# A change to a kernel

A Trainium2 kernel in raw Bass for eight cores. Each change is traced through the code before it is run; then its result is given, and at the end why.

## The inputs

From the reference program:

~~~python
kernel_name = 'mk_cond_resid_d2_seqx_r4_aa43ab'
_drawn_inputs = setup_inputs
def setup_inputs(seed: int=0):
    np.random.seed(seed)
    _w = jnp.asarray
    def _rec_inputs():
        import jax
        import jax.numpy as jnp
        _rk = jax.random.key(seed)
        x = -0.000125 + 0.9999 * jax.random.normal(jax.random.fold_in(_rk, 1), (4, 512, 256), jnp.float32)
        _lenS = 512 - jax.random.randint(jax.random.fold_in(_rk, 7), (4,), 0, max(1, 512 // 4) + 1, jnp.int32)
        _lenS2 = 512 - jax.random.randint(jax.random.fold_in(_rk, 8), (4,), 0, max(1, 512 // 4) + 1, jnp.int32)
        cond_1024 = -0.00493535 + 1.00056 * jax.random.normal(jax.random.fold_in(_rk, 11), (4, 256), jnp.float32)
        return (x, cond_1024)
    x, cond_1024 = _rec_inputs()
    def _L0_cond_setup():
        import jax, jax.numpy as jnp
        import numpy as np
        N, T, D, H = (64, 128, 256, 256)
        key = jax.random.key(seed)
        k1, k2, k3, k4 = jax.random.split(key, 4)
        x = jax.random.normal(k1, (N, T, D), dtype=jnp.float32)
        h0 = jax.random.normal(k2, (N, H), dtype=jnp.float32)
        Wx = jax.random.normal(k3, (D, H), dtype=jnp.float32) / jnp.sqrt(jnp.float32(D))
        Wh = jax.random.normal(k4, (H, H), dtype=jnp.float32) / jnp.sqrt(jnp.float32(H))
        b = jnp.zeros((H,), dtype=jnp.float32)
        return {'x': x, 'h0': h0, 'Wx': Wx, 'Wh': Wh, 'b': b}
    _L0_cond_all = _L0_cond_setup()
    _L0_cond_in = {k: v for k, v in _L0_cond_all.items() if k in ('Wx', 'Wh', 'b')}
    del _L0_cond_all
    def _L1_cond_setup():
        import jax, jax.numpy as jnp
        import numpy as np
        LATENT = 256
        key = jax.random.key(seed)
        k1, k2, k3, k4 = jax.random.split(key, 4)
        B, T, D = (64, 128, LATENT)
        h_t = jax.random.normal(k1, (B, D), dtype=jnp.float32)
        z = jax.random.normal(k2, (B, T, D), dtype=jnp.float32)
        bound = 1.0 / np.sqrt(2 * D)
        W = jax.random.uniform(k3, (D, 2 * D), minval=-bound, maxval=bound, dtype=jnp.float32)
        b = jax.random.uniform(k4, (D,), minval=-bound, maxval=bound, dtype=jnp.float32)
        alpha = jnp.full((D,), 0.1, dtype=jnp.float32)
        return {'h_t': h_t, 'z': z, 'W': W, 'b': b, 'alpha': alpha}
    _L1_cond_all = _L1_cond_setup()
    _L1_cond_in = {k: v for k, v in _L1_cond_all.items() if k in ('W', 'b', 'alpha')}
    del _L1_cond_all
    return {'x': x, 'cond_1024': cond_1024, 'L0_cond_Wx': _L0_cond_in['Wx'], 'L0_cond_Wh': _L0_cond_in['Wh'], 'L0_cond_b': _L0_cond_in['b'], 'L1_cond_W': _L1_cond_in['W'], 'L1_cond_b': _L1_cond_in['b'], 'L1_cond_alpha': _L1_cond_in['alpha']}
def setup_inputs(seed=0):
    import zlib
    import numpy as np
    out = dict(_drawn_inputs(seed))
    spreads = {'L0_cond_b': (0.0, 0.1), 'L1_cond_alpha': (0.10000000149011612, 0.6)}
    factors = {'L1_cond_b': 22.538}
    for name, (base, spread) in spreads.items():
        noise = np.random.default_rng([zlib.crc32(name.encode()), seed]).standard_normal(out[name].shape)
        drawn = base * np.exp(spread * noise) if base else spread * noise
        out[name] = jnp.asarray(drawn.astype(out[name].dtype))
    for name, factor in factors.items():
        out[name] = (out[name] * factor).astype(out[name].dtype)
    return out
~~~

## The kernel

This version passes the check below. Parts that the changes do not touch are left out, as marked.

~~~python
import numpy as np
import concourse.bass as bass
from concourse import mybir
from contextlib import ExitStack
BATCH, TIME, D = 4, 512, 256
CORES = 8
P = 128
TILE = 64
NC = D // P
CHUNKS = 64
STEPS = TIME // CHUNKS
AHEAD = 3
LAG = 2
FULL = 4
SWEEPS = 5
STEPS1 = STEPS * SWEEPS
LAST = STEPS1 - STEPS
BEGUN = FULL + LAG - 1
SLOPE_STEPS = 6
VECTORS = 4 * NC
AGREE = 2.0 ** -17
STORE_ENDS = 2, 4, 6, 7, 8
BANK = 512
FILL = 384
DMA_INC = 16
LOADS = (("vectors", "x5", "x6", "wx0"), ("x7", "wx1"), ("x0", "wh0", "wh1"), ("x1", "x2", "x3", "x4"), ("w1z0", "w1z1"), ("w1h0", "w1h1"))
def width(piece):
    return VECTORS if piece == "vectors" else NC * CHUNKS if piece[0] == "x" else NC * P
def two_recurrences(nc, loads, out):
    fp32 = mybir.dt.float32
    ALU = mybir.AluOpType
    ACT = mybir.ActivationFunctionType
    ctx = ExitStack()
    with ctx:
        def sb(name, shape, dtype=fp32):
            return ctx.enter_context(nc.sbuf_tensor(name, shape, dtype))
        def pb(name, banks=1):
            return ctx.enter_context(nc.psum_tensor(name, [P, BANK] if banks == 1 else [P, banks, BANK], fp32))
        def sem(name):
            return ctx.enter_context(nc.semaphore(name))
# ... lines 41 to 47 left out
        def halves_of(piece):
            return pieces[piece].rearrange("p (c r) -> p c r", c=NC)
        x_cols = [halves_of(f"x{k}") for k in range(STEPS)]
        wx_sb, wh_sb, w1z_sb, w1h_sb = ([halves_of(f"{name}{o}") for o in range(NC)] for name in ("wx", "wh", "w1z", "w1h"))
        bias0_cols, bias1_cols, alpha_cols, cond_cols = (pieces["vectors"][:, i * NC:(i + 1) * NC] for i in range(4))
# ... lines 53 to 55 left out
        leak = sb("leak", [P, NC])
        leak_steps = sb("leak_steps", [P, NC])
        xw = sb("xw", [P, STEPS, NC, CHUNKS])
        h0 = [sb(f"h0_{i}", [P, NC, CHUNKS + 1]) for i in range(2)]
        h1 = [sb(f"h1_{i}", [P, NC, CHUNKS]) for i in range(2)]
        early1 = [sb(f"early1_{i}", [P, NC, CHUNKS]) for i in range(FULL)]
# ... lines 62 to 67 left out
        gate = sb("gate", [P, 2, NC, CHUNKS])
        gated = sb("gated", [P, 2, NC, CHUNKS])
        squares = sb("squares", [P, 2, NC, CHUNKS])
        slopes = sb("slopes", [P, NC, CHUNKS])
        early_squares = [sb(f"early_squares_{u}", [P, NC, CHUNKS]) for u in range(FULL)]
        partly = sb("partly", [P, NC, CHUNKS])
        sloped = sb("sloped", [P, NC, CHUNKS])
        moves = sb("moves", [P, NC, CHUNKS])
# ... lines 76 to 80 left out
        acc0 = [pb(f"acc0_{i}") for i in range(2)]
        acc1 = [pb(f"acc1_{i}", NC) for i in range(2)]
        mixed = pb("mixed", NC)
        count = mixed[:, 1, :]
        def state0(t):
            return h0[t % 2][:, :, 1:CHUNKS + 1] if t % STEPS == STEPS - 1 else h0[t % 2][:, :, 0:CHUNKS]
        def state1(u):
            if u < FULL - 1:
                return early1[u + 1]
            return ends1 if u % STEPS == STEPS - 1 else h1[u % 2]
        def starts1(u):
            return early1[0] if u < STEPS else before1
        def square_place(u):
            return early_squares[u + 1][:, :, :] if u < FULL - 1 else squares[:, u % 2]
        def sum0(t):
            return acc0[t % 2][:, 0:NC * CHUNKS]
        x_banks = {6: acc0[0], 7: acc0[1], 0: acc1[1][:, 0, :], 1: acc1[1][:, 1, :], 2: acc1[0][:, 0, :], 3: acc1[1][:, 0, :], 4: acc1[0][:, 0, :]}
        def x_product(k):
            if k == 5:
                return mixed[:, :, 0:CHUNKS]
            return x_banks[k][:, 0:NC * CHUNKS].rearrange("p (o r) -> p o r", o=NC)
        loaded = [sem(f"part_{i}_loaded") for i in range(len(LOADS))]
        idle_ready = sem("idle_ready")
        cleared = sem("cleared")
        begun = sem("begun")
        leak_made = sem("leak_made")
        x_multiplied = sem("x_multiplied")
        xw_ready = sem("xw_ready")
        half0_ready = sem("half0_ready")
        fed0 = sem("fed0")
        h0_fed = sem("h0_fed")
        h0_known = sem("h0_known")
        summed0 = sem("summed0")
        z_ready = sem("z_ready")
        summed_z = sem("summed_z")
        summed1 = sem("summed1")
        gate_ready = sem("gate_ready")
        gated_ready = sem("gated_ready")
        mixed_ready = sem("mixed_ready")
        h1_ready = sem("h1_ready")
        h1_known = sem("h1_known")
        h1_last = sem("h1_last")
        squared = sem("squared")
        early_squared = sem("early_squared")
        bias1_spread = sem("bias1_spread")
        slope_steps = sem("slope_steps")
        early_slopes = sem("early_slopes")
        z_kept = sem("z_kept")
        z_copied = sem("z_copied")
        out_added = sem("out_added")
# ... lines 131 to 140 left out
        def if_again(engine):
            return engine.If(engine.value_load(again[0:1, 0:1]) != 0)
        def gates(u):
            return NC * (u + 2)
        def states1(u):
            return NC * (u - FULL + 2)
        def known0(t):
            return t - BEGUN + 1
        @block.sync
        def _(sp):
            for i in range(len(LOADS)):
                sp.dma_start(parts[i][:, :], loads[i]).then_inc(loaded[i], DMA_INC)
            for begin, end in zip((0,) + STORE_ENDS, STORE_ENDS):
                sp.wait_ge(out_added, end)
                sp.dma_start(out[:, begin:end], out_cols[:, begin:end]).then_inc(stored, DMA_INC)
            sp.wait_ge(told, 1)
            with if_again(sp):
                sp.sem_inc(sp_knows, 1)
                sp.wait_ge(finished, 1)
                sp.dma_start(out, out_cols[:, :, :, :]).then_inc(stored, DMA_INC)
                sp.wait_ge(stored, (len(STORE_ENDS) + 1) * DMA_INC)
            sp.wait_ge(stored, len(STORE_ENDS) * DMA_INC)
        @block.gpsimd
        def _(pool):
            pool.memset(ones[:, :], 1.0).then_inc(cleared, 1)
            def add_z(u):
                nc.gpsimd.tensor_tensor(z[u % 2][:, :, :], x_cols[u % STEPS], state0(u), ALU.add).then_inc(z_ready, 1)
            def next_starts():
                nc.gpsimd.tensor_copy(before1[:, :, 1:CHUNKS], ends1[:, :, 0:CHUNKS - 1])
                nc.gpsimd.tensor_copy(h1[1][:, :, 0], cond_cols)
                nc.gpsimd.tensor_copy(h1[1][:, :, 1:CHUNKS], ends1[:, :, 0:CHUNKS - 1]).then_inc(h1_ready, NC)
            def keep_starts0():
                return nc.gpsimd.tensor_copy(before0[:, :, :], h0[1][:, :, 0:CHUNKS])
            pool.wait_ge(told, 1)
            with if_again(pool):
                pool.wait_ge(sp_knows, 1)
                pool.wait_ge(h0_known, known0(STEPS1 - 2 + LAG))
                pool.sem_inc(h0_known, -known0(STEPS1 - 2 + LAG))
                pool.sem_inc(h1_last, -NC * SWEEPS)
                keep_starts0().then_inc(act_told, 1)
                pool.wait_ge(h0_known, 1)
                pool.sem_inc(h0_known, -1)
                pool.wait_ge(seeded1, 1)
                add_z(STEPS1 + 1)
                next_starts()
                pool.wait_ge(stored, len(STORE_ENDS) * DMA_INC)
                with pool.Fori(0, CHUNKS):
                    with if_again(pool):
                        for u in range(STEPS):
                            pool.wait_ge(h0_known, u + 1)
                            nc.gpsimd.tensor_tensor(out_cols[:, u, :, :], z[u % 2][:, :, :], (ends1 if u == STEPS - 1 else h1[u % 2])[:, :, :], ALU.add).then_inc(z_copied, 1)
                            if u == STEPS - 3:
                                nc.gpsimd.tensor_tensor(apart[:, 0], before0[:, :, 1:CHUNKS], h0[1][:, :, 1:CHUNKS], ALU.subtract).then_inc(checked, 1)
                                pool.wait_ge(checked, 1)
                                keep_starts0()
                            pool.wait_ge(z_copied, u + 1)
                            add_z(u + 2)
                        nc.gpsimd.tensor_tensor(apart[:, 1], before1[:, :, 1:CHUNKS], ends1[:, :, 0:CHUNKS - 1], ALU.subtract).then_inc(checked, 1)
                        pool.sem_inc(h0_known, -STEPS)
                        pool.sem_inc(z_copied, -STEPS)
                        pool.sem_inc(h1_last, -NC)
                        pool.wait_ge(pool_told, 1)
                        pool.sem_inc(pool_told, -1)
                        next_starts()
                pool.sem_inc(finished, 1)
        @block.tensor
        def _(pe):
            def product(out, rows, w, c, o, start=False):
                for j in range(P // TILE):
                    last = nc.tensor.matmul(out[TILE * j:TILE * (j + 1)], w[o][:, c, TILE * j:TILE * (j + 1)], rows,
                                            start=start, stop=False, skip_group_check=True)
                return last
            def whole_product(out, rows, w, c, o):
                return nc.tensor.matmul(out, w[o][:, c, :], rows, start=False, stop=False, skip_group_check=True)
            def multiply_x_half(k, o, start):
                for c in range(NC):
                    last = product(x_product(k)[:, o, :], x_cols[k][:, c, :], wx_sb, c, o, start=c == 0 and start)
                return last
            def multiply_x(k):
                multiply_x_half(k, 0, True)
                multiply_x_half(k, 1, False).then_inc(x_multiplied, 1)
            def recur0(t, halves=None, multiply=product):
                for c in range(NC):
                    if halves is not None:
                        pe.wait_ge(half0_ready, halves + c + 1)
                    for o in range(NC):
                        done = multiply(sum0(t)[:, o * CHUNKS:(o + 1) * CHUNKS], h0[(t - 1) % 2][:, c, 0:CHUNKS], wh_sb, c, o)
                    done.then_inc(summed0, 1)
            def multiply_z(u, alone=False, multiply=product):
                for o in range(NC):
                    for c in range(NC):
                        if alone:
                            done = multiply(acc1[u % 2][:, o, 0:CHUNKS], z[u % 2][:, c, :], w1z_sb, c, o, start=c == 0)
                        else:
                            done = multiply(acc1[u % 2][:, o, 0:CHUNKS], z[u % 2][:, c, :], w1z_sb, c, o)
                    if alone:
                        done.then_inc(summed_z, 1)
            def recur1(u, halves, multiply=product):
                for c in range(NC):
                    pe.wait_ge(h1_ready, halves + c + 1)
                    for o in range(NC):
                        done = multiply(acc1[u % 2][:, o, 0:CHUNKS], h1[(u - 1) % 2][:, c, :], w1h_sb, c, o)
                        if c == NC - 1:
                            done.then_inc(summed1, 1)
            def full_step(u, fed, multiplied, states, multiply=product):
                recur1(u, states, multiply)
                pe.wait_ge(h0_fed, fed)
                recur0(u + LAG, None, multiply)
                pe.wait_ge(z_ready, multiplied)
                multiply_z(u + 1, False, multiply)
            def full_steps(steps, multiply=product):
                for i in range(steps):
                    full_step(i, i + 1, i + 1, NC * i, multiply)
                pe.sem_inc(h0_fed, -steps)
                pe.sem_inc(z_ready, -steps)
                pe.sem_inc(h1_ready, -NC * steps)
            def count_agreed():
                pe.wait_ge(compared, 2)
                for layer in range(2):
                    done = nc.tensor.matmul(count[0:1, 0:1], agreed[:, layer:layer + 1], ones[:, :], start=layer == 0, stop=layer == 1)
                done.then_inc(counted, 1)
                pe.sem_inc(compared, -2)
            def fill(bank):
                nc.tensor.matmul(bank[:, 0:FILL], idle[:, 0:P], idle[:, :], start=True, stop=True, skip_group_check=True)
# ... lines 265 to 272 left out
                fill(acc1[1][:, o, :])
            fill(acc1[0][:, 0, :])
            pe.wait_ge(loaded[0], DMA_INC)
            multiply_x_half(6, 0, True)
            multiply_x_half(5, 0, True).then_inc(x_multiplied, 1)
            pe.wait_ge(loaded[1], DMA_INC)
            multiply_x_half(6, 1, False).then_inc(x_multiplied, 1)
            multiply_x_half(5, 1, True).then_inc(x_multiplied, 1)
            multiply_x(7)
            pe.wait_ge(loaded[2], DMA_INC)
            pe.wait_ge(fed0, 1)
            recur0(-2, 0)
            multiply_x(0)
            pe.wait_ge(fed0, 2)
            recur0(-1, NC)
            pe.wait_ge(loaded[3], DMA_INC)
            multiply_x(1)
            pe.wait_ge(h0_fed, 1)
            recur0(0)
            multiply_x(2)
            pe.wait_ge(loaded[4], DMA_INC)
            pe.wait_ge(loaded[5], DMA_INC)
            for t in range(1, BEGUN + 1):
                if t in (3, 4):
                    pe.wait_ge(xw_ready, t + 4)
                pe.wait_ge(z_ready, t)
                multiply_z(t - 2, alone=True)
                if t in (2, 3):
                    pe.wait_ge(gate_ready, gates(t - 3))
                    multiply_x(t + 1)
                pe.wait_ge(h0_fed, t + 1)
                recur0(t)
            pe.wait_ge(z_ready, FULL + 2)
            multiply_z(FULL)
            for u in range(FULL, STEPS1):
                full_step(u, u + LAG + 1, u + 3, NC * (u - FULL))
            count_agreed()
            pe.wait_ge(told, 1)
            with if_again(pe):
                pe.sem_inc(h0_fed, -(STEPS1 + LAG))
                pe.sem_inc(z_ready, -(STEPS1 + 2))
                pe.sem_inc(h1_ready, -NC * (STEPS1 - FULL))
                with pe.Fori(0, CHUNKS):
                    with if_again(pe):
# ... lines 317 to 322 left out
        def _(act):
            def seed0(t):
                return nc.scalar.activation(sum0(t), xw[:, t % STEPS, :, :].rearrange("p c r -> p (c r)"), ACT.Copy)
            def step0(t, n):
                if t % STEPS == STEPS - 1:
                    nc.scalar.activation(h0[t % 2][:, :, 0], cond_cols, ACT.Copy)
                act.wait_ge(summed0, n)
                return nc.scalar.activation(state0(t), sum0(t).rearrange("p (c r) -> p c r", c=NC), ACT.Tanh)
            def step0_halves(t, sums):
                for c in range(NC):
                    if t == -AHEAD:
                        act.wait_ge(x_multiplied, 1 + 2 * c)
                        tanh = nc.scalar.activation(state0(t)[:, c, :], sums[c], ACT.Tanh, bias=bias0_cols[:, c:c + 1])
                    else:
                        act.wait_ge(summed0, NC * (t + AHEAD))
                        tanh = nc.scalar.activation(state0(t)[:, c, :], sums[c], ACT.Tanh)
                    if t < -1:
                        tanh.then_inc(half0_ready, 1)
                    elif c == NC - 1:
                        tanh.then_inc(h0_fed, 1)
            def open_gate(u, c, biased=False):
                sums = acc1[u % 2][:, c, 0:CHUNKS]
                if biased:
                    opened = nc.scalar.activation(gate[:, u % 2, c, :], sums, ACT.Sigmoid, bias=bias1_cols[:, c:c + 1])
                else:
                    opened = nc.scalar.activation(gate[:, u % 2, c, :], sums, ACT.Sigmoid)
                opened.then_inc(gate_ready, 1)
            def square(u):
                if u == -1:
                    to, state = early_squares[0][:, :, 0:CHUNKS - 1], early1[0][:, :, 1:CHUNKS]
                else:
                    to, state = square_place(u), state1(u)[:, :, :]
                nc.scalar.activation(to, state, ACT.Square).then_inc(early_squared if u < FULL - 1 else squared, 1)
            def early_tanh1(u):
                for c in range(NC):
                    act.wait_ge(mixed_ready, gates(u - 1) + c + 1)
                    if u == -1:
                        tanh = nc.scalar.activation(early1[0][:, c, 1:CHUNKS], mixed[:, c, 0:CHUNKS - 1], ACT.Tanh)
                    else:
                        tanh = nc.scalar.activation(state1(u)[:, c, :], mixed[:, c, 0:CHUNKS], ACT.Tanh)
                    tanh.then_inc(h1_ready if u == FULL - 1 else h1_known, 1)
            def seed1(u):
                nc.scalar.activation(acc1[u % 2][:, :, 0:CHUNKS], bias1[:, :, :], ACT.Copy)
            act.wait_ge(cleared, 1)
            nc.scalar.activation(begun_signal[:, :], ones[:, :], ACT.Sigmoid)
            act.wait_ge(loaded[0], DMA_INC)
            step0_halves(-3, [mixed[:, c, 0:CHUNKS] for c in range(NC)])
            act.wait_ge(xw_ready, 1)
            seed0(-2).then_inc(fed0, 1)
            act.wait_ge(xw_ready, 3)
            seed0(-1).then_inc(fed0, 1)
            step0_halves(-2, [sum0(-2)[:, c * CHUNKS:(c + 1) * CHUNKS] for c in range(NC)])
            act.wait_ge(half0_ready, 2 * NC)
            nc.scalar.activation(h0[1][:, :, 0], cond_cols, ACT.Copy)
            act.wait_ge(xw_ready, 4)
            seed0(0)
            step0_halves(-1, [sum0(-1)[:, c * CHUNKS:(c + 1) * CHUNKS] for c in range(NC)])
            act.wait_ge(h0_fed, 1)
            act.wait_ge(xw_ready, 5)
            seed0(1)
            for t in range(BEGUN):
                step0(t, NC * (t + AHEAD)).then_inc(h0_fed, 1)
                for c in range(NC):
                    act.wait_ge(summed_z, NC * t + c + 1)
                    open_gate(t - 1, c, biased=True)
                if t >= 1:
                    early_tanh1(t - 2)
                if t < BEGUN - 1:
                    act.wait_ge(h0_fed, t + 2)
                    if t < 3:
                        act.wait_ge(xw_ready, 6 + t)
                    seed0(t + 2)
            act.wait_ge(bias1_spread, 1)
            act.wait_ge(gate_ready, gates(FULL - 1))
            seed1(FULL + 1)
            step0(BEGUN, NC * (BEGUN + AHEAD)).then_inc(h0_known, 1)
            early_tanh1(FULL - 1)
            seed0(BEGUN + 1).then_inc(h0_fed, 1)
            square(-1)
            square(0)
            act.wait_ge(h1_ready, states1(FULL - 1))
            square(FULL - 1)
            for u in range(FULL, STEPS1):
                j = u % STEPS
                for c in range(NC):
                    act.wait_ge(summed1, NC * (u - FULL) + c + 1)
                    open_gate(u, c)
                if u < FULL + 2:
                    square(u - FULL + 1)
                if u >= LAST:
                    nc.scalar.activation(out_cols[:, j, :, :], z[u % 2][:, :, :], ACT.Copy).then_inc(z_kept, 1)
                if u < STEPS1 - 1:
                    act.wait_ge(gate_ready, gates(u))
                    seed1(u + 2)
                for c in range(NC):
                    act.wait_ge(mixed_ready, gates(u - 1) + c + 1)
                    nc.scalar.activation(state1(u)[:, c, :], mixed[:, c, 0:CHUNKS], ACT.Tanh).then_inc(h1_last if j == STEPS - 1 else h1_ready, 1)
                if u < STEPS1 - 1:
                    step0(u + LAG, NC * (u + LAG + AHEAD)).then_inc(h0_known, 1)
                    seed0(u + LAG + 1).then_inc(h0_fed, 1)
                if u < LAST - 1:
                    if j == STEPS - 1:
# ... lines 425 to 429 left out
            with if_again(act):
# ... lines 431 to 433 left out
                act.sem_inc(act_told, -1)
                step0(STEPS1 - 1 + LAG, NC * (STEPS1 - 1 + LAG + AHEAD)).then_inc(h0_known, 1)
                seed0(STEPS1 + LAG).then_inc(h0_fed, 1)
                act.sem_inc(summed0, -NC * (STEPS1 + LAG - 1 + AHEAD))
                with act.Fori(0, CHUNKS):
                    with if_again(act):
                        for u in range(STEPS):
# ... lines 441 to 443 left out
                            for c in range(NC):
                                act.wait_ge(mixed_ready, NC * u + c + 1)
                                nc.scalar.activation(state1(STEPS + u)[:, c, :], mixed[:, c, 0:CHUNKS], ACT.Tanh).then_inc(h1_last if u == STEPS - 1 else h1_ready, 1)
                            step0(u + LAG, NC * (u + 1)).then_inc(h0_known, 1)
                            seed0(u + LAG + 1).then_inc(h0_fed, 1)
                        act.sem_inc(summed1, -NC * STEPS)
                        act.sem_inc(mixed_ready, -NC * STEPS)
# ... lines 451 to 454 left out
        def _(dve):
            def add_bias0(k, n):
                dve.wait_ge(x_multiplied, n)
                nc.vector.tensor_tensor(xw[:, k, :, :], x_product(k), bias0_cols.unsqueeze(2).broadcast_to([P, NC, CHUNKS]), ALU.add).then_inc(xw_ready, 1)
            def seed1(u):
                return nc.vector.tensor_copy(acc1[u % 2][:, :, 0:CHUNKS], bias1_cols.unsqueeze(2).broadcast_to([P, NC, CHUNKS]))
            def add_z(u):
                nc.vector.tensor_tensor(z[u % 2][:, :, :], x_cols[u % STEPS], state0(u), ALU.add).then_inc(z_ready, 1)
            def open_half(u, c, gates_done):
                dve.wait_ge(gate_ready, gates_done + c + 1)
                nc.vector.tensor_tensor(gated[:, u % 2, c, :], gate[:, u % 2, c, :], z[u % 2][:, c, :], ALU.mult).then_inc(gated_ready, 1)
            def mix_half(u, c, n, before=None):
                dve.wait_ge(gated_ready, NC * n + c + 1)
                if before is None:
                    step = nc.vector.tensor_tensor(mixed[:, c, 0:CHUNKS], leaked[:, c, :], gated[:, u % 2, c, :], ALU.add)
                else:
                    step = nc.vector.scalar_tensor_tensor(mixed[:, c, 0:CHUNKS], before[:, c, :], leak[:, c:c + 1], gated[:, u % 2, c, :], ALU.mult, ALU.add)
                step.then_inc(mixed_ready, 1)
            def mix(u):
                for c in range(NC):
                    open_half(u, c, gates(u - 1))
                for c in range(NC):
                    mix_half(u, c, u)
            def add_slope(factor):
                if factor < FULL:
                    dve.wait_ge(early_squared, factor + 1)
                elif factor % STEPS != STEPS - 1:
                    dve.wait_ge(squared, factor - FULL + 1)
                so_far = leak_steps[:, :].unsqueeze(2).broadcast_to([P, NC, CHUNKS - 1]) if factor % STEPS == 0 else slopes[:, :, 1:CHUNKS]
                return nc.vector.scalar_tensor_tensor(slopes[:, :, 1:CHUNKS], square_place(factor - 1)[:, :, 0:CHUNKS - 1], 1.0, so_far, ALU.subtract, ALU.mult)
            def multiply_leak(u):
                nc.vector.tensor_tensor(leaked[:, :, :], h1[(u - 1) % 2][:, :, :], leak[:, :].unsqueeze(2).broadcast_to([P, NC, CHUNKS]), ALU.mult)
            def keep_starts1():
                nc.vector.tensor_copy(before1[:, :, :], h1[1][:, :, :])
            def keep_starts0():
                nc.vector.tensor_copy(before0[:, :, :], h0[1][:, :, 0:CHUNKS])
            def slope_starts(u):
                done = (u // STEPS) * SLOPE_STEPS
                dve.wait_ge(slope_steps, done + 1)
                nc.vector.tensor_tensor(partly[:, :, 1:CHUNKS], slopes[:, :, 1:CHUNKS], starts1(u)[:, :, 0:CHUNKS - 1], ALU.mult).then_inc(slope_steps, 1)
            def finish_slope_starts(u):
                dve.wait_ge(squared, u - FULL + 1)
                dve.wait_ge(slope_steps, (u // STEPS) * SLOPE_STEPS + 2)
                nc.vector.scalar_tensor_tensor(sloped[:, :, 1:CHUNKS], square_place(u - 1)[:, :, 0:CHUNKS - 1], 1.0, partly[:, :, 1:CHUNKS], ALU.subtract, ALU.mult)\
                    .then_inc(slope_steps, 1)
            def next_starts1(u):
                done = (u // STEPS) * SLOPE_STEPS
                dve.wait_ge(slope_steps, done + 3)
                add_slope(u).then_inc(slope_steps, 1)
                for c in range(NC):
                    dve.wait_ge(h1_last, (u // STEPS) * NC + c + 1)
                    nc.vector.tensor_tensor(moves[:, c, 1:CHUNKS], ends1[:, c, 0:CHUNKS - 1], sloped[:, c, 1:CHUNKS], ALU.subtract).then_inc(slope_steps, 1)
                for c in range(NC):
                    dve.wait_ge(slope_steps, done + 5 + c)
                    nc.vector.tensor_tensor_scan(h1[1][:, c, :], slopes[:, c, :], moves[:, c, :], 0.0, ALU.mult, ALU.add).then_inc(h1_ready, 1)
            def difference(layer):
                started, ended = (before0[:, :, 1:CHUNKS], h0[1][:, :, 1:CHUNKS]) if layer == 0 else (before1[:, :, 1:CHUNKS], ends1[:, :, 0:CHUNKS - 1])
                nc.vector.tensor_tensor(apart[:, layer], started, ended, ALU.subtract).then_inc(checked, 1)
            def find_farthest(layer):
                dve.wait_ge(checked, 2 * layer + 1)
                nc.vector.tensor_reduce(farthest[:, layer:layer + 1], apart[:, layer], mybir.AxisListType.XY, ALU.max, apply_absolute_value=True).then_inc(checked, 1)
            def count_small(layer):
                dve.wait_ge(checked, 2 * layer + 2)
                nc.vector.tensor_scalar(agreed[:, layer:layer + 1], farthest[:, layer:layer + 1], AGREE, 1.0, ALU.is_le, ALU.mult).then_inc(compared, 1)
            def judge():
                dve.wait_ge(counted, 1)
                return nc.vector.tensor_scalar(again[:, :], count[0:1, 0:1], float(2 * P), 1.0, ALU.not_equal, ALU.mult)
            nc.vector.memset(idle[:, :], 0.0).then_inc(idle_ready, 1)
            nc.vector.memset(slopes[:, :, :], 0.0)
            dve.wait_ge(loaded[0], DMA_INC)
            nc.vector.tensor_copy(moves[:, :, 0], cond_cols)
            nc.vector.tensor_copy(early1[0][:, :, 0], cond_cols)
            nc.vector.tensor_scalar(leak[:, :], alpha_cols, -1.0, 1.0, ALU.mult, ALU.add).then_inc(leak_made, 1)
            nc.vector.tensor_copy(bias1[:, :, :], bias1_cols.unsqueeze(2).broadcast_to([P, NC, CHUNKS])).then_inc(bias1_spread, 1)
            add_bias0(6, 2)
            dve.wait_ge(half0_ready, NC)
            add_bias0(5, 3)
            add_bias0(7, 4)
            add_bias0(0, 5)
            add_bias0(1, 6)
            dve.wait_ge(h0_fed, 1)
            add_z(-1)
            add_bias0(2, 7)
            dve.wait_ge(h0_fed, 2)
            add_z(0)
            dve.wait_ge(leak_made, 1)
            nc.vector.tensor_scalar(leak_steps[:, :], leak[:, :], 0.0, 1.0, ALU.max, ALU.min).then_inc(leak_made, 1)
            for c in range(NC):
                dve.wait_ge(gate_ready, c + 1)
                nc.vector.tensor_tensor(mixed[:, c, 0:CHUNKS], gate[:, 1, c, :], z[1][:, c, :], ALU.mult).then_inc(mixed_ready, 1)
            for u in range(STEPS1):
                j = u % STEPS
                if u < FULL:
                    if u < STEPS.bit_length() - 1:
                        dve.wait_ge(leak_made, 2 + u)
                        nc.vector.tensor_tensor(leak_steps[:, :], leak_steps[:, :], leak_steps[:, :], ALU.mult).then_inc(leak_made, 1)
                    if u == 0:
                        dve.wait_ge(mixed_ready, NC)
                    dve.wait_ge(h0_fed, u + 3)
                    add_z(u + 1)
                    if u < 2:
                        add_bias0(u + 3, u + STEPS)
                    for c in range(NC):
                        open_half(u, c, gates(u - 1))
                    for c in range(NC):
                        dve.wait_ge(h1_known, NC * u + c + 1)
                        mix_half(u, c, u, early1[u])
                    if u == FULL - 2:
                        seed1(FULL)
                else:
# ... lines 565 to 569 left out
                if u == FULL - 1:
                    dve.wait_ge(h1_ready, states1(u))
                    multiply_leak(u + 1)
                    dve.wait_ge(h0_known, known0(u + 2))
                    add_z(u + 2)
                    add_slope(0).then_inc(early_slopes, 1)
                    dve.wait_ge(early_slopes, 1)
                    add_slope(1).then_inc(early_slopes, 1)
                elif u >= FULL and u < STEPS1 - 1:
                    if u < FULL + 2:
                        dve.wait_ge(early_slopes, u - FULL + 2)
                        add_slope(u - FULL + 2).then_inc(early_slopes, 1)
                        dve.wait_ge(early_slopes, u - FULL + 3)
                    if u < LAST and j == STEPS - 2:
                        add_slope(u).then_inc(slope_steps, 1)
                        slope_starts(u + 1)
                    elif u < LAST and j < STEPS - 1:
# ... lines 587 to 615 left out
            dve.wait_ge(told, 1)
            with if_again(dve):
                dve.sem_inc(gate_ready, -gates(STEPS1 - 1))
                dve.sem_inc(gated_ready, -NC * STEPS1)
                dve.sem_inc(checked, -4)
                dve.sem_inc(counted, -1)
                seed1(STEPS1 + 1).then_inc(seeded1, 1)
                with dve.Fori(0, CHUNKS):
                    with if_again(dve):
# ... lines 625 to 633 left out
                        dve.wait_ge(checked, 2)
                        nc.vector.tensor_reduce(farthest[:, :], apart[:, :], mybir.AxisListType.XY, ALU.max, apply_absolute_value=True).then_inc(checked, 1)
                        dve.wait_ge(checked, 3)
                        nc.vector.tensor_scalar(agreed[:, :], farthest[:, :], AGREE, 1.0, ALU.is_le, ALU.mult).then_inc(compared, 2)
                        judge().then_inc(checked, 1)
                        dve.wait_ge(checked, 4)
# ... lines 640 to 644 left out
def build_program(nc):
    loads = [nc.dram_tensor(f"part_{i}_dram", [P, sum(width(name) for name in names)], mybir.dt.float32, kind="ExternalInput").ap() for i, names in enumerate(LOADS)]
    out = nc.dram_tensor("out_dram", [P, STEPS, NC, CHUNKS], mybir.dt.float32, kind="ExternalOutput").ap()
    two_recurrences(nc, loads, out)
    return nc
# ... lines 650 to 652 left out
    def units(a):
        return np.ascontiguousarray(np.moveaxis(np.asarray(a).reshape(NC, P, -1), 0, 1))
    def cols(b):
        return units(b)[:, :, 0]
# ... lines 657 to 661 left out
    vectors = [cols(L0_cond_b), cols(L1_cond_b), cols(L1_cond_alpha)]
    xs, conds = np.asarray(x), np.asarray(cond_1024)
    maps = []
    for core in range(CORES):
# ... lines 666 to 674 left out
~~~

## The check

Each version is built for the chip and then run in the instruction-level simulator with its race detector on. The run must end, and the outputs must be finite and agree with the reference within bounds. A version can fail by a data race, a semaphore race, a deadlock, NaN or inf, wrong values, a read of memory that it has not written, or a refusal by the build. The simulator fills memory that was never written with NaN and refuses most reads of bytes that still belong to an earlier tile. The race detector takes semaphore waits and drains, with what follows from them, as order. Queue order serves between TensorE's matmuls and transposes, except in the row-tile case below; on another engine it does not order a compute instruction's write after an earlier compute instruction's read, whatever the distance. It also counts as data races, when nothing orders them, two engines on one PSUM bank and 32-partition quadrant, reads included; two matmuls from different row tiles of one tiling mode into one bank and quadrant; and two Pool instructions in which different Q7 cores both read or both write the same 16 partitions, the cores being counted from each operand's start partition. A wait on an engine's compute instruction covers its earlier compute instructions. Most reads of SBUF or PSUM bytes last written under another tensor's name are refused, padding included.

## Change 1, to the kernel above

~~~diff
--- before.py
+++ after.py
@@ -9,21 +9,23 @@
 NC = D // P
 CHUNKS = 64
 STEPS = TIME // CHUNKS
-AHEAD = 3
+AHEAD = 2
 LAG = 2
-FULL = 4
+EARLY = 1
+FULL = 6
 SWEEPS = 5
 STEPS1 = STEPS * SWEEPS
 LAST = STEPS1 - STEPS
 BEGUN = FULL + LAG - 1
 SLOPE_STEPS = 6
+POOL_SLOPES = FULL - 2
 VECTORS = 4 * NC
 AGREE = 2.0 ** -17
 STORE_ENDS = 2, 4, 6, 7, 8
 BANK = 512
 FILL = 384
 DMA_INC = 16
-LOADS = (("vectors", "x5", "x6", "wx0"), ("x7", "wx1"), ("x0", "wh0", "wh1"), ("x1", "x2", "x3", "x4"), ("w1z0", "w1z1"), ("w1h0", "w1h1"))
+LOADS = (("vectors", "x6", "wx0", "wx1"), ("x7", "x0", "x1", "wh0", "wh1"), ("x2", "w1z0", "w1z1"), ("x3", "x4", "x5"), ("w1h0", "w1h1"))
 def width(piece):
     return VECTORS if piece == "vectors" else NC * CHUNKS if piece[0] == "x" else NC * P
 def two_recurrences(nc, loads, out):
@@ -69,7 +71,9 @@
         gated = sb("gated", [P, 2, NC, CHUNKS])
         squares = sb("squares", [P, 2, NC, CHUNKS])
         slopes = sb("slopes", [P, NC, CHUNKS])
-        early_squares = [sb(f"early_squares_{u}", [P, NC, CHUNKS]) for u in range(FULL)]
+        early_squares = [sb(f"early_squares_{i}", [P, NC, CHUNKS]) for i in range(2)]
+        pool_squares = sb("pool_squares", [P, NC, CHUNKS - 1])
+        pool_slopes = sb("pool_slopes", [P, NC, CHUNKS - 1])
         partly = sb("partly", [P, NC, CHUNKS])
         sloped = sb("sloped", [P, NC, CHUNKS])
         moves = sb("moves", [P, NC, CHUNKS])
@@ -91,13 +95,11 @@
         def starts1(u):
             return early1[0] if u < STEPS else before1
         def square_place(u):
-            return early_squares[u + 1][:, :, :] if u < FULL - 1 else squares[:, u % 2]
+            return early_squares[u % 2][:, :, :] if u < FULL - 1 else squares[:, u % 2]
         def sum0(t):
             return acc0[t % 2][:, 0:NC * CHUNKS]
-        x_banks = {6: acc0[0], 7: acc0[1], 0: acc1[1][:, 0, :], 1: acc1[1][:, 1, :], 2: acc1[0][:, 0, :], 3: acc1[1][:, 0, :], 4: acc1[0][:, 0, :]}
+        x_banks = {6: acc0[0], 7: acc0[1], 0: mixed[:, 0, :], 1: mixed[:, 1, :], 2: acc1[1][:, 0, :], 3: acc1[0][:, 0, :], 4: acc1[1][:, 0, :], 5: acc1[0][:, 0, :]}
         def x_product(k):
-            if k == 5:
-                return mixed[:, :, 0:CHUNKS]
             return x_banks[k][:, 0:NC * CHUNKS].rearrange("p (o r) -> p o r", o=NC)
         loaded = [sem(f"part_{i}_loaded") for i in range(len(LOADS))]
         idle_ready = sem("idle_ready")
@@ -124,6 +126,7 @@
         early_squared = sem("early_squared")
         bias1_spread = sem("bias1_spread")
         slope_steps = sem("slope_steps")
+        pool_steps = sem("pool_steps")
         early_slopes = sem("early_slopes")
         z_kept = sem("z_kept")
         z_copied = sem("z_copied")
@@ -141,7 +144,9 @@
         def if_again(engine):
             return engine.If(engine.value_load(again[0:1, 0:1]) != 0)
         def gates(u):
-            return NC * (u + 2)
+            return NC * (u + EARLY + 1)
+        def summed(u):
+            return u + EARLY + 1
         def states1(u):
             return NC * (u - FULL + 2)
         def known0(t):
@@ -171,6 +176,23 @@
                 nc.gpsimd.tensor_copy(h1[1][:, :, 1:CHUNKS], ends1[:, :, 0:CHUNKS - 1]).then_inc(h1_ready, NC)
             def keep_starts0():
                 return nc.gpsimd.tensor_copy(before0[:, :, :], h0[1][:, :, 0:CHUNKS])
+            def multiply_slope(factor):
+                state = early1[0][:, :, 1:CHUNKS] if factor == 0 else early1[factor][:, :, 0:CHUNKS - 1]
+                so_far = leak_steps[:, :].unsqueeze(2).broadcast_to([P, NC, CHUNKS - 1]) if factor == 0 else slopes[:, :, 1:CHUNKS]
+                pool.wait_ge(h1_known, NC * (factor + EARLY))
+                nc.gpsimd.tensor_tensor(pool_squares[:, :, :], state, state, ALU.mult).then_inc(pool_steps, 1)
+                pool.wait_ge(pool_steps, 3 * factor + 1)
+                nc.gpsimd.tensor_tensor(pool_slopes[:, :, :], pool_squares[:, :, :], so_far, ALU.mult).then_inc(pool_steps, 1)
+                pool.wait_ge(pool_steps, 3 * factor + 2)
+                last = nc.gpsimd.tensor_tensor(slopes[:, :, 1:CHUNKS], pool_slopes[:, :, :], so_far, ALU.subtract)
+                if factor < POOL_SLOPES - 1:
+                    last.then_inc(pool_steps, 1)
+                    pool.wait_ge(pool_steps, 3 * factor + 3)
+                else:
+                    last.then_inc(early_slopes, 1)
+            pool.wait_ge(leak_made, STEPS.bit_length() + 1)
+            for factor in range(POOL_SLOPES):
+                multiply_slope(factor)
             pool.wait_ge(told, 1)
             with if_again(pool):
                 pool.wait_ge(sp_knows, 1)
@@ -273,44 +295,40 @@
                 fill(acc1[1][:, o, :])
             fill(acc1[0][:, 0, :])
             pe.wait_ge(loaded[0], DMA_INC)
-            multiply_x_half(6, 0, True)
-            multiply_x_half(5, 0, True).then_inc(x_multiplied, 1)
+            multiply_x_half(6, 0, True).then_inc(x_multiplied, 1)
+            multiply_x_half(6, 1, False).then_inc(x_multiplied, 1)
             pe.wait_ge(loaded[1], DMA_INC)
-            multiply_x_half(6, 1, False).then_inc(x_multiplied, 1)
-            multiply_x_half(5, 1, True).then_inc(x_multiplied, 1)
             multiply_x(7)
+            multiply_x(0)
+            pe.wait_ge(fed0, 1)
+            recur0(-1, 0)
+            multiply_x(1)
             pe.wait_ge(loaded[2], DMA_INC)
-            pe.wait_ge(fed0, 1)
-            recur0(-2, 0)
-            multiply_x(0)
-            pe.wait_ge(fed0, 2)
-            recur0(-1, NC)
-            pe.wait_ge(loaded[3], DMA_INC)
-            multiply_x(1)
+            multiply_x(2)
             pe.wait_ge(h0_fed, 1)
             recur0(0)
-            multiply_x(2)
-            pe.wait_ge(loaded[4], DMA_INC)
-            pe.wait_ge(loaded[5], DMA_INC)
+            pe.wait_ge(loaded[3], DMA_INC)
             for t in range(1, BEGUN + 1):
-                if t in (3, 4):
+                if t <= 4:
                     pe.wait_ge(xw_ready, t + 4)
-                pe.wait_ge(z_ready, t)
+                pe.wait_ge(z_ready, summed(t - 2))
                 multiply_z(t - 2, alone=True)
-                if t in (2, 3):
-                    pe.wait_ge(gate_ready, gates(t - 3))
-                    multiply_x(t + 1)
+                if t <= 3:
+                    if t > 1:
+                        pe.wait_ge(gate_ready, gates(t - 3))
+                    multiply_x(t + 2)
                 pe.wait_ge(h0_fed, t + 1)
                 recur0(t)
-            pe.wait_ge(z_ready, FULL + 2)
+            pe.wait_ge(loaded[4], DMA_INC)
+            pe.wait_ge(z_ready, summed(FULL))
             multiply_z(FULL)
             for u in range(FULL, STEPS1):
-                full_step(u, u + LAG + 1, u + 3, NC * (u - FULL))
+                full_step(u, u + LAG + 1, summed(u + 1), NC * (u - FULL))
             count_agreed()
             pe.wait_ge(told, 1)
             with if_again(pe):
                 pe.sem_inc(h0_fed, -(STEPS1 + LAG))
-                pe.sem_inc(z_ready, -(STEPS1 + 2))
+                pe.sem_inc(z_ready, -summed(STEPS1))
                 pe.sem_inc(h1_ready, -NC * (STEPS1 - FULL))
                 with pe.Fori(0, CHUNKS):
                     with if_again(pe):
@@ -328,18 +346,15 @@
                     nc.scalar.activation(h0[t % 2][:, :, 0], cond_cols, ACT.Copy)
                 act.wait_ge(summed0, n)
                 return nc.scalar.activation(state0(t), sum0(t).rearrange("p (c r) -> p c r", c=NC), ACT.Tanh)
-            def step0_halves(t, sums):
-                for c in range(NC):
-                    if t == -AHEAD:
-                        act.wait_ge(x_multiplied, 1 + 2 * c)
-                        tanh = nc.scalar.activation(state0(t)[:, c, :], sums[c], ACT.Tanh, bias=bias0_cols[:, c:c + 1])
-                    else:
-                        act.wait_ge(summed0, NC * (t + AHEAD))
-                        tanh = nc.scalar.activation(state0(t)[:, c, :], sums[c], ACT.Tanh)
-                    if t < -1:
-                        tanh.then_inc(half0_ready, 1)
-                    elif c == NC - 1:
-                        tanh.then_inc(h0_fed, 1)
+            def first_step0():
+                for c in range(NC):
+                    act.wait_ge(x_multiplied, 1 + c)
+                    nc.scalar.activation(state0(-2)[:, c, :], sum0(-2)[:, c * CHUNKS:(c + 1) * CHUNKS], ACT.Tanh, bias=bias0_cols[:, c:c + 1]).then_inc(half0_ready, 1)
+            def second_step0():
+                for c in range(NC):
+                    act.wait_ge(summed0, NC)
+                    tanh = nc.scalar.activation(state0(-1)[:, c, :], sum0(-1)[:, c * CHUNKS:(c + 1) * CHUNKS], ACT.Tanh)
+                tanh.then_inc(h0_fed, 1)
             def open_gate(u, c, biased=False):
                 sums = acc1[u % 2][:, c, 0:CHUNKS]
                 if biased:
@@ -348,10 +363,7 @@
                     opened = nc.scalar.activation(gate[:, u % 2, c, :], sums, ACT.Sigmoid)
                 opened.then_inc(gate_ready, 1)
             def square(u):
-                if u == -1:
-                    to, state = early_squares[0][:, :, 0:CHUNKS - 1], early1[0][:, :, 1:CHUNKS]
-                else:
-                    to, state = square_place(u), state1(u)[:, :, :]
+                to, state = square_place(u), state1(u)[:, :, :]
                 nc.scalar.activation(to, state, ACT.Square).then_inc(early_squared if u < FULL - 1 else squared, 1)
             def early_tanh1(u):
                 for c in range(NC):
@@ -366,31 +378,27 @@
             act.wait_ge(cleared, 1)
             nc.scalar.activation(begun_signal[:, :], ones[:, :], ACT.Sigmoid)
             act.wait_ge(loaded[0], DMA_INC)
-            step0_halves(-3, [mixed[:, c, 0:CHUNKS] for c in range(NC)])
-            act.wait_ge(xw_ready, 1)
-            seed0(-2).then_inc(fed0, 1)
+            first_step0()
+            nc.scalar.activation(h0[1][:, :, 0], cond_cols, ACT.Copy)
+            act.wait_ge(xw_ready, 2)
+            seed0(-1).then_inc(fed0, 1)
             act.wait_ge(xw_ready, 3)
-            seed0(-1).then_inc(fed0, 1)
-            step0_halves(-2, [sum0(-2)[:, c * CHUNKS:(c + 1) * CHUNKS] for c in range(NC)])
-            act.wait_ge(half0_ready, 2 * NC)
-            nc.scalar.activation(h0[1][:, :, 0], cond_cols, ACT.Copy)
+            seed0(0)
+            second_step0()
+            act.wait_ge(h0_fed, 1)
             act.wait_ge(xw_ready, 4)
-            seed0(0)
-            step0_halves(-1, [sum0(-1)[:, c * CHUNKS:(c + 1) * CHUNKS] for c in range(NC)])
-            act.wait_ge(h0_fed, 1)
-            act.wait_ge(xw_ready, 5)
             seed0(1)
             for t in range(BEGUN):
                 step0(t, NC * (t + AHEAD)).then_inc(h0_fed, 1)
                 for c in range(NC):
-                    act.wait_ge(summed_z, NC * t + c + 1)
+                    act.wait_ge(summed_z, NC * (t + EARLY - 1) + c + 1)
                     open_gate(t - 1, c, biased=True)
-                if t >= 1:
+                if t >= 2 - EARLY:
                     early_tanh1(t - 2)
                 if t < BEGUN - 1:
                     act.wait_ge(h0_fed, t + 2)
-                    if t < 3:
-                        act.wait_ge(xw_ready, 6 + t)
+                    if t < 4:
+                        act.wait_ge(xw_ready, t + 5)
                     seed0(t + 2)
             act.wait_ge(bias1_spread, 1)
             act.wait_ge(gate_ready, gates(FULL - 1))
@@ -398,8 +406,8 @@
             step0(BEGUN, NC * (BEGUN + AHEAD)).then_inc(h0_known, 1)
             early_tanh1(FULL - 1)
             seed0(BEGUN + 1).then_inc(h0_fed, 1)
-            square(-1)
-            square(0)
+            square(FULL - 3)
+            square(FULL - 2)
             act.wait_ge(h1_ready, states1(FULL - 1))
             square(FULL - 1)
             for u in range(FULL, STEPS1):
@@ -407,8 +415,6 @@
                 for c in range(NC):
                     act.wait_ge(summed1, NC * (u - FULL) + c + 1)
                     open_gate(u, c)
-                if u < FULL + 2:
-                    square(u - FULL + 1)
                 if u >= LAST:
                     nc.scalar.activation(out_cols[:, j, :, :], z[u % 2][:, :, :], ACT.Copy).then_inc(z_kept, 1)
                 if u < STEPS1 - 1:
@@ -474,10 +480,14 @@
                 for c in range(NC):
                     open_half(u, c, gates(u - 1))
                 for c in range(NC):
-                    mix_half(u, c, u)
+                    mix_half(u, c, u + EARLY - 1)
+            def begin_mix(u):
+                for c in range(NC):
+                    dve.wait_ge(gate_ready, c + 1)
+                    nc.vector.tensor_tensor(mixed[:, c, 0:CHUNKS], gate[:, u % 2, c, :], z[u % 2][:, c, :], ALU.mult).then_inc(mixed_ready, 1)
             def add_slope(factor):
                 if factor < FULL:
-                    dve.wait_ge(early_squared, factor + 1)
+                    dve.wait_ge(early_squared, factor - POOL_SLOPES + 1)
                 elif factor % STEPS != STEPS - 1:
                     dve.wait_ge(squared, factor - FULL + 1)
                 so_far = leak_steps[:, :].unsqueeze(2).broadcast_to([P, NC, CHUNKS - 1]) if factor % STEPS == 0 else slopes[:, :, 1:CHUNKS]
@@ -527,38 +537,35 @@
             nc.vector.tensor_scalar(leak[:, :], alpha_cols, -1.0, 1.0, ALU.mult, ALU.add).then_inc(leak_made, 1)
             nc.vector.tensor_copy(bias1[:, :, :], bias1_cols.unsqueeze(2).broadcast_to([P, NC, CHUNKS])).then_inc(bias1_spread, 1)
             add_bias0(6, 2)
-            dve.wait_ge(half0_ready, NC)
-            add_bias0(5, 3)
-            add_bias0(7, 4)
-            add_bias0(0, 5)
-            add_bias0(1, 6)
+            dve.wait_ge(leak_made, 1)
+            nc.vector.tensor_scalar(leak_steps[:, :], leak[:, :], 0.0, 1.0, ALU.max, ALU.min).then_inc(leak_made, 1)
+            for i in range(STEPS.bit_length() - 1):
+                dve.wait_ge(leak_made, 2 + i)
+                nc.vector.tensor_tensor(leak_steps[:, :], leak_steps[:, :], leak_steps[:, :], ALU.mult).then_inc(leak_made, 1)
+            add_bias0(7, 3)
+            add_bias0(0, 4)
+            add_bias0(1, 5)
             dve.wait_ge(h0_fed, 1)
             add_z(-1)
-            add_bias0(2, 7)
+            add_bias0(2, 6)
             dve.wait_ge(h0_fed, 2)
             add_z(0)
-            dve.wait_ge(leak_made, 1)
-            nc.vector.tensor_scalar(leak_steps[:, :], leak[:, :], 0.0, 1.0, ALU.max, ALU.min).then_inc(leak_made, 1)
-            for c in range(NC):
-                dve.wait_ge(gate_ready, c + 1)
-                nc.vector.tensor_tensor(mixed[:, c, 0:CHUNKS], gate[:, 1, c, :], z[1][:, c, :], ALU.mult).then_inc(mixed_ready, 1)
+            add_bias0(3, 7)
+            begin_mix(-1)
             for u in range(STEPS1):
                 j = u % STEPS
                 if u < FULL:
-                    if u < STEPS.bit_length() - 1:
-                        dve.wait_ge(leak_made, 2 + u)
-                        nc.vector.tensor_tensor(leak_steps[:, :], leak_steps[:, :], leak_steps[:, :], ALU.mult).then_inc(leak_made, 1)
-                    if u == 0:
+                    if u == 1 - EARLY:
                         dve.wait_ge(mixed_ready, NC)
                     dve.wait_ge(h0_fed, u + 3)
                     add_z(u + 1)
-                    if u < 2:
-                        add_bias0(u + 3, u + STEPS)
                     for c in range(NC):
                         open_half(u, c, gates(u - 1))
+                    if u < 2:
+                        add_bias0(u + 4, u + 8)
                     for c in range(NC):
-                        dve.wait_ge(h1_known, NC * u + c + 1)
-                        mix_half(u, c, u, early1[u])
+                        dve.wait_ge(h1_known, NC * (u + EARLY - 1) + c + 1)
+                        mix_half(u, c, u + EARLY - 1, early1[u])
                     if u == FULL - 2:
                         seed1(FULL)
                 else:
@@ -572,14 +579,12 @@
                     multiply_leak(u + 1)
                     dve.wait_ge(h0_known, known0(u + 2))
                     add_z(u + 2)
-                    add_slope(0).then_inc(early_slopes, 1)
-                    dve.wait_ge(early_slopes, 1)
-                    add_slope(1).then_inc(early_slopes, 1)
+                    for i in range(2):
+                        dve.wait_ge(early_slopes, 1 + i)
+                        add_slope(POOL_SLOPES + i).then_inc(early_slopes, 1)
                 elif u >= FULL and u < STEPS1 - 1:
-                    if u < FULL + 2:
-                        dve.wait_ge(early_slopes, u - FULL + 2)
-                        add_slope(u - FULL + 2).then_inc(early_slopes, 1)
-                        dve.wait_ge(early_slopes, u - FULL + 3)
+                    if u == FULL:
+                        dve.wait_ge(early_slopes, 3)
                     if u < LAST and j == STEPS - 2:
                         add_slope(u).then_inc(slope_steps, 1)
                         slope_starts(u + 1)
@@ -616,7 +621,7 @@
             dve.wait_ge(told, 1)
             with if_again(dve):
                 dve.sem_inc(gate_ready, -gates(STEPS1 - 1))
-                dve.sem_inc(gated_ready, -NC * STEPS1)
+                dve.sem_inc(gated_ready, -NC * (STEPS1 + EARLY - 1))
                 dve.sem_inc(checked, -4)
                 dve.sem_inc(counted, -1)
                 seed1(STEPS1 + 1).then_inc(seeded1, 1)
~~~

### Trace

1. Hunks, in order.
 - Constants: AHEAD 3→2, EARLY=1, FULL 4→6 (BEGUN=7), POOL_SLOPES=4. LOADS is regrouped into five parts.
 - Buffers: two `early_squares`, plus `pool_squares` and `pool_slopes`. `square_place` is indexed u % 2.
 - `x_banks`: x0 and x1 move to the two `mixed` banks, x2 and x4 to acc1[1] bank 0, x3 and x5 to acc1[0] bank 0. x5 loses its split form.
 - Semaphore `pool_steps`; helpers `gates` and `summed`.
 - Pool: `multiply_slope` four times before `told`.
 - PE: prologue now starts at x6 in acc0[0].
 - ACT: `first_step0` and `second_step0` replace `step0_halves`; squares are re-planned.
 - DVE: `wait_ge(half0_ready, NC)` is removed, leak powers move earlier, `begin_mix` is added, bias adds are reordered, slopes are shared with Pool.

2. Constants and gates. gates(u)=2(u+2), as before. summed(-1)=1 and summed(6)=8, which is z adds -1..6; summed(STEPS1)=42=STEPS1+2. `known0(t)=t-6`, so u+2=7 gives 1 at u=5, which `step0(7)` raises. `gated_ready` is unchanged at EARLY=1. Summed0 waits: NC*(t+2), with recur0(-1) supplying the first two. These agree.

3. Leak chain. leak gives 1, the clamp 2, and three squarings (STEPS.bit_length()=4) reach 5. Pool waits `STEPS.bit_length() + 1`=5. `slopes` is memset by DVE before those increments, so the Pool wait covers it.

4. Pool slopes. factor 0 waits h1_known 2, after `early_tanh1(-1)` filled early1[0] columns 1..63; factor 3 waits 8, after early1[3]. `state*state*so_far - so_far` equals (s²-1)·so_far, the same sign as the VectorE form. Writing `pool_squares` again for factor 1 follows `pool_steps` ≥ 3. factor 3's last instruction raises early_slopes to 1. All operands are SBUF, starting at partition 0, which GpSimd may use.

5. Handing slopes to DVE. At u=5 it waits early_slopes 1, then `add_slope(4)` waits early_squared 1 and reads early_squares[1], written by `square(3)`. `add_slope(5)` waits early_squared 2 and reads early_squares[0] from `square(4)`. At u=6, early_slopes 3 is reached, and j=6=STEPS-2 runs `add_slope(6)` on squared ≥ 1 from `square(5)`. The indexes fit.

6. x products and counts. x_multiplied: x6 gives 1 and 2, x7 3, x0 4, x1 5, x2 6, x3 7, x4 8, x5 9. `add_bias0` waits are 2,3,4,5,6,7, then u+8 = 8 and 9. Does PE stall? At t=1 it needs xw_ready 5 (x2 added), at t=2 6 (x3), at t=3 7 (x4, added at u=0), at t=4 8 (x5, at u=1). For u=0 DVE needs gate_ready 4, from `open_gate(0)` after multiply_z(0) at t=2, which precedes t=3. No cycle appears in these lines.

7. Reuse of `mixed`. x0 and x1 are read by DVE's adds, then `begin_mix` writes there. It waits gate_ready 1, which follows multiply_z(-1), and PE issued that only after `wait_ge(xw_ready, 5)`. That wait closes the write-after-read.

8. ACT's first step and PE's second half. PE runs `multiply_x_half(6, 0, True).then_inc(x_multiplied, 1)` and, with no wait between, `multiply_x_half(6, 1, False).then_inc(x_multiplied, 1)`. `x_banks[6]` is acc0[0], so half 0 is columns 0:64 and half 1 columns 64:128 of one 2 KiB bank, on all four quadrants. ACT's `first_step0` with c=0 does `act.wait_ge(x_multiplied, 1)` and reads `sum0(-2)[:, 0:64]`. sum0(-2) is acc0[-2 % 2] = acc0[0]. Is anything holding PE's half 1 back until ACT has read, or ACT until half 1 is done? ACT's other earlier waits are `cleared` and `loaded[0]`; PE has none here. So ACT's read of the bank and PE's writes to it are unordered. The Trainium skill's PSUM page says a TensorE write against a ScalarE read in one bank and quadrant collides even at disjoint columns. The old code avoided this with x5, whose halves lay in separate `mixed` banks. This is a bank conflict.

9. ACT and DVE on the same bank. `add_bias0(6, 2)` waits x_multiplied 2 and reads all of acc0[0]; `first_step0` with c=1 also waits 2 and reads acc0[0]. Previously DVE read acc0[0] while ACT read `mixed`, and `dve.wait_ge(half0_ready, NC)` guarded `add_bias0(5, 3)`. That wait is gone and nothing replaces it. Two reads from different engines in one bank also count, so this is a second conflict.

10. `seed0(0)` on acc0[0]. ACT earlier reads acc0[0] in `first_step0`, then writes it after `act.wait_ge(xw_ready, 3)`. The third xw increment comes from `add_bias0(0, 4)`, which waits x_multiplied 4; PE reaches that before its half0_ready wait in `recur0(-1, 0)`. So nothing in the chain covers completion of ACT's own reads, and the old `act.wait_ge(half0_ready, 2 * NC)` was removed. Queue order on ACT does not order a write after an earlier read for the detector. A third race.

11. Accumulation flags. For x7, start on o=0, c=0 clears the bank acc0[1]; o=1 overwrites then adds; the seed is written after xw_ready 2, and `recur0(-1)` waits `fed0`. acc0[0] likewise: x6 leaves bits set on columns 0:128, so recur0(0) adds to the seed. Values look sound. Remaining loop lines partly left out: kernel.

12. Weighing. Counts, slopes and values hold where visible. The faults are all in the prologue: first met is ACT's read of acc0[0] half 0 against PE's writes of half 1, with no wait in either direction on any schedule; the ACT/DVE reads of step 9 and the write-after-read of step 10 follow. The forecast is a reported data race on a PSUM bank.

Verdict before the run: it fails with a data race (chance of passing: 4 in 100).

### Result

The version failed with a data race.

~~~text
PsumBankConflict: PSUM bank conflict (core 0): Activation READ(acc0_0) and the earlier PE WRITE(acc0_0) both use PSUM bank 0, partitions 0-31, and nothing orders them: the earlier instruction is PE instruction #18 and engine Activation is only synchronized with PE instructions through #15.
Prior Instruction I-208 :  PE Matmult out=[dt.float32@acc0_0_set+64:[[512, 64], [1, 64]]] in=[dt.float32@part_0_set+72:[[648, 128], [1, 64]], dt.float32@part_0_set+520:[[648, 128], [1, 64]]] start_tensor_calc=False stop_tensor_calc=False tile_size=(128, 64) tile_position=(0, 0) 
Current Instruction I-1463 : ACT Activation wait:S[x_multiplied]>=1 out=[dt.float32@h0_0_set:[[130, 128], [1, 64]]] in=[dt.float32@acc0_0_set:[[512, 128], [1, 64]], dt.float32@part_0_set:[[648, 128], [1, 1]], 1, 0] func=ActivationFunctionType.Tanh  update:S[half0_ready]++1
~~~

## Trying a fix

Step 8 found this: Activation I-1463 waits only `x_multiplied`>=1 while PE #18, I-208, writes acc0_0+64, unordered after #15. Repair: wait `NC` before either read; restore DVE's `half0_ready` wait before `add_bias0(6, 2)`, which also mends steps 9 and 10 and keeps the five-part plan.

~~~diff
--- before.py
+++ after.py
@@ -349,5 +349,5 @@
             def first_step0():
                 for c in range(NC):
-                    act.wait_ge(x_multiplied, 1 + c)
+                    act.wait_ge(x_multiplied, NC)
                     nc.scalar.activation(state0(-2)[:, c, :], sum0(-2)[:, c * CHUNKS:(c + 1) * CHUNKS], ACT.Tanh, bias=bias0_cols[:, c:c + 1]).then_inc(half0_ready, 1)
             def second_step0():
@@ -537,4 +537,5 @@
             nc.vector.tensor_scalar(leak[:, :], alpha_cols, -1.0, 1.0, ALU.mult, ALU.add).then_inc(leak_made, 1)
             nc.vector.tensor_copy(bias1[:, :, :], bias1_cols.unsqueeze(2).broadcast_to([P, NC, CHUNKS])).then_inc(bias1_spread, 1)
+            dve.wait_ge(half0_ready, NC)
             add_bias0(6, 2)
             dve.wait_ge(leak_made, 1)
~~~

ACT now reads acc0[0] after both x6 halves, DVE after both tanh reads, and `xw_ready` 3 then carries those reads to `seed0(0)`. PE raises 2 without waiting on anything that stands behind these two waits on either engine, so no cycle is added and no count moves. The remaining risk is a fault hidden behind the first, mostly in left-out loop lines that now start at FULL = 6; the printed prologue chains otherwise hold. Chance of passing: 80 in 100.

The patched version passed the check.

The pass confirms both hunks together, neither tested alone; the patched version was not run on a chip. The patch cures the fault. It gives up the overlap of ACT's first tanh with x6's half 1, and holds DVE's `add_bias0(6, 2)`, with the leak powers queued behind it, until both tanhs are done. Putting the two x6 halves in the separate `mixed` banks would keep the first overlap, but x0 and x1 are multiplied into those banks, so they would need other banks or further waits. The `half0_ready` wait is not restored to its old place: before the change it stood after `add_bias0(6, 2)` and guarded `add_bias0(5, 3)`. Any wait of PE for DVE's memset of `idle` would be in left-out lines; that memset stands ahead of the added wait, so it closes no cycle.

## Why change 1 failed

Two engines on one PSUM bank and 32-partition quadrant need an order between them, even at disjoint columns and even when both only read; the check and the Trainium skill's PSUM page both state it. Before the change ACT's first tanh read `mixed`, one bank per half, and `half0_ready` held DVE back from that product.

The fault can show on a chip too: by that page an overlapping TensorE write and ScalarE read raises an error and the reader mostly gets wrong data. Whether the two overlap in a given run was not run.

The trace in hindsight. The forecast was right, for the right cause. Step 8 decided it and holds: it names the reported pair.

Steps 9 and 10 hold on the printed lines, though no message shows their faults and neither was run alone. The patched version has neither: DVE's read follows both tanhs through `half0_ready`, and `act.wait_ge(xw_ready, 3)` then covers ACT's own reads before `seed0(0)`.

Step 11 notes that part of the loop is left out; no finding rests on it.

To carry over. When a change lets an engine consume the first half of a matmul product early, check that the second half goes to another PSUM bank or quadrant, or that a wait orders the two accesses, the write after the read or, as in the patch, the read after the write. Without such an order, disjoint columns of one bank and quadrant still conflict.
